# Rescheduling of the gate projection, the GRU output product and the gate-input delivery in the fused MoE and GRU kernel

A Trainium2 kernel in raw Bass, reviewed for correctness before it was run.

## The reference

~~~python
import numpy as np
import jax
import jax.numpy as jnp
def _softmax(x, axis=-1):
    return jax.nn.softmax(x, axis=axis)
def _gelu(x):
    return jax.nn.gelu(x, approximate=True)
def _silu(x):
    return jax.nn.silu(x)
def _sigmoid(x):
    return jax.nn.sigmoid(x)
def _layernorm(x, axis=-1, eps=1e-05):
    m = jnp.mean(x, axis=axis, keepdims=True)
    v = jnp.var(x, axis=axis, keepdims=True)
    return (x - m) / jnp.sqrt(v + eps)
def _scatter_add(tgt, idx, src, axis=0):
    return tgt.at[idx].add(src)
def _segment_sum(src, seg, n):
    return jax.ops.segment_sum(src, seg, n)
kernel_name = 'mk_cond_resid_d2_seqx_r4_f08289'
def setup_inputs(seed: int=0):
    np.random.seed(seed)
    _w = jnp.asarray
    def _rec_inputs():
        import jax
        import jax.numpy as jnp
        _rk = jax.random.key(seed)
        x = -0.0002928 + 1 * jax.random.normal(jax.random.fold_in(_rk, 1), (8, 512, 256), jnp.float32)
        _lenS = 512 - jax.random.randint(jax.random.fold_in(_rk, 7), (8,), 0, max(1, 512 // 4) + 1, jnp.int32)
        _lenS2 = 512 - jax.random.randint(jax.random.fold_in(_rk, 8), (8,), 0, max(1, 512 // 4) + 1, jnp.int32)
        cond_1024 = 0.0061147 + 1.02565 * jax.random.normal(jax.random.fold_in(_rk, 11), (8, 256), jnp.float32)
        return (x, cond_1024)
    x, cond_1024 = _rec_inputs()
    def _L0_cond_setup():
        import jax, jax.numpy as jnp
        import numpy as np
        D, HS, HE, E, K = (256, 512, 256, 8, 2)
        B, T = (4, 256)
        N_SHARED = 1
        key = jax.random.key(seed)
        ks = jax.random.split(key, 9)
        g = lambda k, shape, s: jax.random.normal(k, shape, jnp.float32) * s
        return {'x': g(ks[0], (B, T, D), 1.0), 't_emb': g(ks[1], (B, D), 1.0), 'router_W': g(ks[2], (2 * D, E), 0.01), 'router_bias': jnp.zeros((E,), jnp.float32), 'w1': g(ks[3], (D, HS), 0.02), 'w3': g(ks[4], (D, HS), 0.02), 'w2': g(ks[5], (HS, D), 0.02), 'W1e': g(ks[6], (E, D, HE), 0.02), 'W2e': g(ks[7], (E, HE, D), 0.02)}
    _L0_cond_all = _L0_cond_setup()
    _L0_cond_in = {k: v for k, v in _L0_cond_all.items() if k in ('router_W', 'router_bias', 'w1', 'w3', 'w2', 'W1e', 'W2e')}
    del _L0_cond_all
    def _L1_cond_setup():
        import jax, jax.numpy as jnp
        import numpy as np
        B, T, C = (64, 128, 256)
        key = jax.random.key(seed)
        ks = jax.random.split(key, 17)
        s_in = 1.0 / np.sqrt(C)
        def lin(kw, kb, fan_in):
            s = 1.0 / np.sqrt(fan_in)
            W = jax.random.uniform(kw, (C, fan_in), jnp.float32, -s, s)
            b = jax.random.uniform(kb, (C,), jnp.float32, -s, s)
            return (W, b)
        Wxz, bxz = lin(ks[0], ks[1], C)
        Whz, bhz = lin(ks[2], ks[3], C)
        Wxr, bxr = lin(ks[4], ks[5], C)
        Whr, bhr = lin(ks[6], ks[7], C)
        Wxh, bxh = lin(ks[8], ks[9], C)
        Whh, bhh = lin(ks[10], ks[11], C)
        Whq, bhq = lin(ks[12], ks[13], C)
        X = jax.random.normal(ks[14], (B, T, C), jnp.float32)
        h0 = jax.random.normal(ks[15], (B, C), jnp.float32)
        return {'X': X, 'h0': h0, 'Wxz': Wxz, 'bxz': bxz, 'Whz': Whz, 'bhz': bhz, 'Wxr': Wxr, 'bxr': bxr, 'Whr': Whr, 'bhr': bhr, 'Wxh': Wxh, 'bxh': bxh, 'Whh': Whh, 'bhh': bhh, 'Whq': Whq, 'bhq': bhq}
    _L1_cond_all = _L1_cond_setup()
    _L1_cond_in = {k: v for k, v in _L1_cond_all.items() if k in ('Wxz', 'bxz', 'Whz', 'bhz', 'Wxr', 'bxr', 'Whr', 'bhr', 'Wxh', 'bxh', 'Whh', 'bhh', 'Whq', 'bhq')}
    del _L1_cond_all
    return {'x': x, 'cond_1024': cond_1024, 'L0_cond_router_W': _L0_cond_in['router_W'], 'L0_cond_router_bias': _L0_cond_in['router_bias'], 'L0_cond_w1': _L0_cond_in['w1'], 'L0_cond_w3': _L0_cond_in['w3'], 'L0_cond_w2': _L0_cond_in['w2'], 'L0_cond_W1e': _L0_cond_in['W1e'], 'L0_cond_W2e': _L0_cond_in['W2e'], 'L1_cond_Wxz': _L1_cond_in['Wxz'], 'L1_cond_bxz': _L1_cond_in['bxz'], 'L1_cond_Whz': _L1_cond_in['Whz'], 'L1_cond_bhz': _L1_cond_in['bhz'], 'L1_cond_Wxr': _L1_cond_in['Wxr'], 'L1_cond_bxr': _L1_cond_in['bxr'], 'L1_cond_Whr': _L1_cond_in['Whr'], 'L1_cond_bhr': _L1_cond_in['bhr'], 'L1_cond_Wxh': _L1_cond_in['Wxh'], 'L1_cond_bxh': _L1_cond_in['bxh'], 'L1_cond_Whh': _L1_cond_in['Whh'], 'L1_cond_bhh': _L1_cond_in['bhh'], 'L1_cond_Whq': _L1_cond_in['Whq'], 'L1_cond_bhq': _L1_cond_in['bhq']}
def reference(x, cond_1024, L0_cond_router_W, L0_cond_router_bias, L0_cond_w1, L0_cond_w3, L0_cond_w2, L0_cond_W1e, L0_cond_W2e, L1_cond_Wxz, L1_cond_bxz, L1_cond_Whz, L1_cond_bhz, L1_cond_Wxr, L1_cond_bxr, L1_cond_Whr, L1_cond_bhr, L1_cond_Wxh, L1_cond_bxh, L1_cond_Whh, L1_cond_bhh, L1_cond_Whq, L1_cond_bhq):
    import jax
    import jax.numpy as jnp
    def _L0_cond_ref(x, t_emb, router_W, router_bias, w1, w3, w2, W1e, W2e):
        import jax, jax.numpy as jnp
        import numpy as np
        D, HS, HE, E, K = (256, 512, 256, 8, 2)
        B, T = (4, 256)
        N_SHARED = 1
        Bb, Tt, C = x.shape
        xf = x.reshape(-1, C)
        tf = jnp.broadcast_to(t_emb[:, None, :], (Bb, Tt, C)).reshape(-1, C)
        N = xf.shape[0]
        shared = jax.nn.silu(xf @ w1) * (xf @ w3) @ w2
        s = jax.nn.sigmoid((jnp.concatenate([xf, tf], axis=-1) @ router_W).astype(jnp.float32))
        sel_scores = s + router_bias
        _, topk_idx = jax.lax.top_k(sel_scores, K)
        s_sel = jnp.take_along_axis(s, topk_idx, axis=1)
        denom = s_sel.sum(axis=1, keepdims=True)
        gates = jnp.where(denom > 1e-09, s_sel / (denom + 1e-09), 1.0 / K).astype(x.dtype)
        combine = jnp.zeros((N, E), x.dtype).at[jnp.arange(N)[:, None], topk_idx].add(gates)
        h = jax.nn.gelu(jnp.einsum('nc,ech->enh', xf, W1e), approximate=False)
        y = jnp.einsum('enh,ehc->enc', h, W2e)
        routed = jnp.einsum('ne,enc->nc', combine, y)
        return ((shared + routed) / (N_SHARED + K)).reshape(Bb, Tt, C)
    def _L1_cond_ref(X, h0, Wxz, bxz, Whz, bhz, Wxr, bxr, Whr, bhr, Wxh, bxh, Whh, bhh, Whq, bhq):
        import jax, jax.numpy as jnp
        import numpy as np
        B, T, C = (64, 128, 256)
        Xz = jnp.einsum('btc,hc->tbh', X, Wxz) + bxz
        Xr = jnp.einsum('btc,hc->tbh', X, Wxr) + bxr
        Xh = jnp.einsum('btc,hc->tbh', X, Wxh) + bxh
        def step(H, xs):
            xz, xr, xh = xs
            Z = jax.nn.sigmoid(xz + H @ Whz.T + bhz)
            R = jax.nn.sigmoid(xr + H @ Whr.T + bhr)
            H_tilda = jnp.tanh(xh + R * H @ Whh.T + bhh)
            H_new = Z * H + (1.0 - Z) * H_tilda
            Y = H_new @ Whq.T + bhq
            return (H_new, Y)
        _, Ys = jax.lax.scan(step, h0, (Xz, Xr, Xh))
        return jnp.transpose(Ys, (1, 0, 2))
    x = x + _L0_cond_ref(x, cond_1024, L0_cond_router_W, L0_cond_router_bias, L0_cond_w1, L0_cond_w3, L0_cond_w2, L0_cond_W1e, L0_cond_W2e)
    x = x + _L1_cond_ref(x, cond_1024, L1_cond_Wxz, L1_cond_bxz, L1_cond_Whz, L1_cond_bhz, L1_cond_Wxr, L1_cond_bxr, L1_cond_Whr, L1_cond_bhr, L1_cond_Wxh, L1_cond_bxh, L1_cond_Whh, L1_cond_bhh, L1_cond_Whq, L1_cond_bhq)
    return x
_drawn_inputs = setup_inputs
def setup_inputs(seed=0):
    import zlib
    import numpy as np
    out = dict(_drawn_inputs(seed))
    spreads = {'L0_cond_router_bias': (0.0, 0.554)}
    factors = {'cond_1024': 2.983,
     'L0_cond_router_W': 8.0,
     'L0_cond_w1': 7.149,
     'L0_cond_w3': 7.03,
     'L0_cond_w2': 7.05,
     'L0_cond_W1e': 4.449,
     'L0_cond_W2e': 4.341,
     'L1_cond_bxz': 47.982,
     'L1_cond_Whz': 4.074,
     'L1_cond_bhz': 52.178,
     'L1_cond_Wxr': 40.356,
     'L1_cond_bxr': 64.0,
     'L1_cond_Whr': 64.0,
     'L1_cond_bhr': 64.0,
     'L1_cond_bxh': 20.631,
     'L1_cond_bhh': 21.956,
     'L1_cond_Whh': 3.397,
     'L1_cond_bhq': 5.762}
    for name, (base, spread) in spreads.items():
        noise = np.random.default_rng([zlib.crc32(name.encode()), seed]).standard_normal(out[name].shape)
        drawn = base * np.exp(spread * noise) if base else spread * noise
        out[name] = jnp.asarray(drawn.astype(out[name].dtype))
    for name, factor in factors.items():
        out[name] = (out[name] * factor).astype(out[name].dtype)
    return out
~~~

## The kernel before

This version passed the check below.

Parts that the change does not touch are left out, as marked.

~~~python
import concourse.bass as bass
from concourse import mybir
from contextlib import ExitStack
def moe_then_gru(nc, x, cond, router_w, router_b, w1, w3, w2, we1, we2,
                 wxz, bxz, whz, bhz, wxr, bxr, whr, bhr, wxh, bxh, whh, bhh, whq, bhq, out):
    F32 = mybir.dt.float32
    F32R = mybir.dt.float32r
    ALU = mybir.AluOpType
    ACT = mybir.ActivationFunctionType
    AX = mybir.AxisListType
    B, T, C = x.shape
    P = 128
    TS = P // B
    NT = T // TS
    KC = C // P
    HS = w1.shape[1]
    NE = we1.shape[0]
    HE = we1.shape[2]
    NSH = HS // P
    NUP = NSH + NE
    NDN = 1 + NE
    NG = 4
    GW = C // NG
    Q = 32
    NI = GW // Q
    GATES = 3
    RW = GATES * GW
    PAIR = 2 * P
    XRING = NT // 2
    FEW = 2
    TOP_K = 2
    SHARE = 1.0 / (1 + TOP_K)
    HALF = TS // 2
    AHEAD = 3
    ctx = ExitStack()
    with ctx:
        def sb(name, shape, dtype=F32):
            return ctx.enter_context(nc.sbuf_tensor(name, shape, dtype))
        def sem(name):
            return ctx.enter_context(nc.semaphore(name))
# ... lines 41 to 109 left out
        r_bank = ctx.enter_context(nc.psum_tensor("r_bank", [P, 512], F32))
        zc_bank = ctx.enter_context(nc.psum_tensor("zc_bank", [P, 512], F32))
        up_ps = [ctx.enter_context(nc.psum_tensor(f"up_ps{i}", [P, 512], F32)) for i in range(2)]
        dn_ps = [ctx.enter_context(nc.psum_tensor(f"dn_ps{i}", [P, 512], F32)) for i in range(2)]
        misc = ctx.enter_context(nc.psum_tensor("misc", [P, 512], F32))
        aux = ctx.enter_context(nc.psum_tensor("aux", [P, 512], F32))
        r_ps, z_ps, c_ps = r_bank[:, 0:GW], zc_bank[:, 0:GW], zc_bank[:, GW:2 * GW]
        tr_ps = [r_bank, zc_bank]
        by_group = nc.dram_tensor("gate_inputs_by_group", [NG, P, RW], F32, kind="Internal").ap()
# ... lines 119 to 156 left out
        xp_stored = [sem(f"xp_stored{q}") for q in range(2)]
        xs_first = sem("xs_first")
        xs_second = sem("xs_second")
        xs_step = [sem(f"xs_step{s}") for s in range(AHEAD)]
        bits_set = sem("bits_set")
        xs_zeroed = sem("xs_zeroed")
        seeded_r = sem("seeded_r")
        seeded_zc = sem("seeded_zc")
# ... lines 165 to 189 left out
        EARLY = 4
        WEIGHTS = [(0, "x", 0), (2, "x", 1), (4, "x", 2), (1, "h", 0), (3, "h", 1), (5, "h", 2), (6, "q", 0)]
        WSCALE = {"x": [1.0, 1.0, 1.0], "h": [1.0, 1.0, 0.5], "q": [1.0]}
        HEAD_TR = [("x", 0), ("x", 1), ("cond", 0)]
        ROUND_TR = [[], [], [("w", 0), ("w", 1)], [("w", 2)], [("w", 3), ("w", 4)], [("w", 5), ("w", 6)], [], []]
        GROUPS = HEAD_TR + sum(ROUND_TR, [])
        NTR = len(GROUPS)
        WEIGHTS_DONE = GROUPS.index(("w", len(WEIGHTS) - 1)) + 1
# ... lines 198 to 200 left out
        LDR, LDX, LDH = 16 * 3, 16 * 3, 16 * 4
        LDB = 16 * (2 * GATES + 1)
        COLS = [slice(i * GW, (i + 1) * GW) for i in range(GATES)]
        def w13_cols(half):
            return slice(half * HS // 2, (half + 1) * HS // 2)
        def in_round(e):
            sizes = [len(HEAD_TR)] + [len(r) for r in ROUND_TR]
            return range(sum(sizes[:e + 1]), sum(sizes[:e + 2]))
        def evacuate(m):
# ... lines 210 to 213 left out
            if kind == "cond":
                return condT[:, :, :].rearrange("p k t -> p (k t)"), src[:, 0:C], 1.0
            _, part, gate = WEIGHTS[i]
            s = WSCALE[part][gate]
            if part == "x":
                return wxT[:, :, :, COLS[gate]], src[:, 0:KC * C].rearrange("p (k j n) -> p k j n", k=KC, j=NG), s
            if part == "h":
                return whT[:, gate, :, :].rearrange("p k c -> p (k c)"), src[:, 0:KC * C], s
            return wqT[:, :, :].rearrange("p k c -> p (k c)"), src[:, 0:KC * C], s
        def sig(p):
            return first_sig if p == 0 else later_sig
        UNITS = [~0, ~1, ~2, ~3] + list(range(NE))
        NGR = 1 + NE
        UP_MM = 2 * KC * 3
        SPAN = 2 * TS
        FIRST_STEP = 7
        FIRST_R = SPAN - FIRST_STEP - TS
        NPAIR = NT // 2
        PIECES = 2
        PCOLS = GATES * C // PIECES
        PROJ1 = {2: (-2, 0, 0), 3: (-2, 0, 1), 4: (-2, 1, 0), 5: (-2, 1, 1), 18: (-1, 0, 0), 19: (-1, 0, 1), 20: (-1, 1, 0), 21: (-1, 1, 1)}
        X1_2 = {1: -2, 17: -1}
        OUT2 = {2: -4, 18: -3}
        LAST_DOWN2 = {0: -2, 16: -1}
        UP_ORDER = [SPAN - 1] + [r for r in range(SPAN - 1) if r not in OUT2 and r not in LAST_DOWN2]
        SHARED_UP = {3: 4, 6: 7, 8: 9, 10: 11, 12: 13, 24: 25, 26: 27, 28: 29}
        BOTH, EVEN_TILE, ODD_TILE = (0, 2), (0, 1), (1, 2)
        UP_GAP2, begin = {}, 0
        for r in UP_ORDER:
            end = begin + (3 if r in X1_2 else 5)
            UP_GAP2[r] = [(m, BOTH) for m in range(begin, end)]
            begin = end
            if r in SHARED_UP:
                halved = begin
                UP_GAP2[r].append((halved, EVEN_TILE))
                begin += 1
            elif r in SHARED_UP.values():
                UP_GAP2[r].append((halved, ODD_TILE))
        assert begin == len(UNITS) * UP_MM
        def chunks_of(g):
            return NSH if g == 0 else HE // P
        def in_slots(kind, i, tile, count):
            return [(kind, i, tile, part, 0, 2) for part in range(count)]
        FIRST_HALVES = [(0, k, h) for k in range(chunks_of(0)) for h in range(2)]
        NEXT_HALVES = [(g, k, h) for g in range(1, NGR - 1) for k in range(chunks_of(g)) for h in range(2)]
        DOWNS1 = {r: [] for r in range(SPAN)}
        GAP2 = {r: [] for r in range(SPAN)}
        def place_downs(r, tile, halves):
            for g, k in dict.fromkeys(half[:2] for half in halves):
                taken = [half[2] for half in halves if half[:2] == (g, k)]
                DOWNS1[r].append(("down", g, tile, k, taken[0], taken[-1] + 1))
        for base, here in ((22, 0), (6, -1)):
            for i in range(10):
                place_downs(base + i, here, NEXT_HALVES[3 * i:3 * i + 3])
        for early, here, later in ((15, 0, 0), (SPAN - 1, -1, 1)):
            place_downs(early, later, FIRST_HALVES[0:2])
            for i in range(2):
                place_downs((early + 1 + i) % SPAN, here, FIRST_HALVES[3 * i + 2:3 * i + 5])
        for r, tile in OUT2.items():
            GAP2[r] = in_slots("out", 0, tile, NI)
        for r, tile in LAST_DOWN2.items():
            GAP2[r] = in_slots("down", NE, tile, HE // P)
        ADD2 = {0: [(8, -2)], 1: [(0, -1)], 7: [(1, -1)], 8: [(2, -1)], 9: [(3, -1)], 11: [(4, -1)], 12: [(5, -1)], 13: [(6, -1)], 15: [(7, -1)],
                16: [(8, -1)], 17: [(0, 0)], 23: [(1, 0)], 24: [(2, 0)], 25: [(3, 0)], 27: [(4, 0)], 28: [(5, 0)], 29: [(6, 0)], 31: [(7, 0)]}
        UP_ACT2 = {3: 0, 6: 1, 8: 2, 10: 3, 13: 4, 15: 5, 20: 6, 22: 7, 24: 8, 26: 9, 28: 10, 31: 11}
        SILU1 = {4: 0, 7: 1, 9: 2, 11: 3}
        HIDDEN1 = {5: 0, 8: 1, 10: 2, 12: 3}
        HIDDEN_SOONER = (8, 10)
        UP_ACT2_FIRST = {9: 2, 12: 3, 15: 4, 18: 5, 20: 6, 23: 7, 25: 8, 27: 9, 29: 10, 31: 11}
        SILU1_FIRST = {10: 2, 13: 3}
        HIDDEN1_FIRST = {11: 2, 14: 3}
        def first_or(p, first, later):
            return first if p == 1 else later
        BIAS2 = {3: (0, -2), 5: (1, -2), 19: (0, -1), 21: (1, -1)}
        FINISH2 = {2: -4, 18: -3}
        BIASED1 = {3: -3, 19: -2}
        LATE_XT2 = {14: 0, 20: 1}
        X_HIGH2, X_LOW2 = 21, 22
        LOGITS2 = {15: (0, 0), 19: (0, 1), 21: (1, 0), 23: (1, 1)}
        BASE1, TANH1 = 24, 25
        ROUTE_AHEAD1 = [r for r in range(26, SPAN) for _ in range(2)]
        ROUTE1 = [0, 1, 2, 6, 13, 14, 15, 16, 17, 18, 20, 21]
        FIRST_UPS = 30
        UP_FIRST, begin = {}, FIRST_UPS
        for r in [r for r in range(FIRST_R, SPAN - 1) if r not in LAST_DOWN2]:
            end = begin + (3 if r in X1_2 else 5 if r in LOGITS2 or r in (12, 13, 14, 25, 29) else 6)
            UP_FIRST[r] = [(m, BOTH) for m in range(begin, end)]
            begin = end
        assert begin == len(UNITS) * UP_MM
        def ups_of(pair, r):
            return UP_FIRST.get(r, ()) if pair == 1 and FIRST_R <= r < SPAN - 1 else UP_GAP2.get(r, ()) if 0 <= pair < NPAIR else ()
        LATE_LOADS = NG * 2 * KC + 1
        def place_xT(t):
            return t if t < EARLY else EARLY + t % 4
        def pair_xT(p):
            at = place_xT(2 * p)
            return xT_all[:, at:at + 2, :, :].rearrange("p n k t -> p (n k t)")
        def x_of(t):
# ... lines 312 to 314 left out
        def down_bank(g):
            return dn_ps[0] if g % 2 == 1 or g == NE else dn_ps[1]
        def place_of(n, s):
            sp = s + TS * ((n + 1) % 2)
            return (n + 1) // 2 + (sp >= FIRST_STEP), (sp - FIRST_STEP) % SPAN
        def stages(n):
            return 0 <= n < NT, 0 <= n + 1 < NT, 0 <= n - 1 < NT
        def x1_bank(t):
            return misc if t % 2 == 0 else aux
        def last_bank(h):
            return misc if h else aux
        def iterations(body):
            for n in range(NT + 1):
# ... lines 328 to 330 left out
        def _(sp):
# ... lines 332 to 334 left out
            def load_gru(r, loaded):
                sp.dma_start(raw[r][:, :, :], gru_w[r].rearrange("(o p) c -> p o c", p=P)).then_inc(loaded, 16)
            load_x(0, slice(0, 1))
            for half in range(2):
                cols = w13_cols(half)
                sp.dma_start(w1_raw[:, :, cols], w1[:, cols].rearrange("(k p) h -> p k h", p=P)).then_inc(ld_w13[half][0], 16)
            def load_we1(i):
                some = slice(FEW * i, FEW * (i + 1))
                sp.dma_start(we1_raw[:, some], we1[some].rearrange("e (k p) h -> p e k h", p=P)).then_inc(ld_we1[i], 16)
            def load_we2(i):
                some = slice(FEW * i, FEW * (i + 1))
                sp.dma_start(we2_sb[:, some], we2[some].rearrange("e (k p) c -> p e k c", p=P)).then_inc(ld_we2[i], 16)
            load_x(1, slice(2, EARLY))
            sp.dma_start(rw_sb[:, :, :], router_w.rearrange("(k p) e -> p k e", p=P)).then_inc(ld_router, 16)
            sp.dma_start(cond_tok[:, :], cond.rearrange("b (a c) -> b a c", a=1).to_broadcast([B, TS, C])).then_inc(ld_router, 16)
# ... lines 350 to 353 left out
            load_we1(1)
            for r, part, _ in WEIGHTS:
                if part == "x":
                    load_gru(r, ld_gru_x)
            load_we1(2)
            load_we2(1)
            for r, part, _ in WEIGHTS:
                if part != "x":
                    load_gru(r, ld_gru_h)
            load_we1(3)
            load_we2(2)
            load_we2(3)
            sp.wait_ge(consts_ready, 1)
            for j in range(NG):
                sp.dma_start(h0_rows[Q * j:Q * j + B, :, :], cond[:, GW * j:GW * (j + 1)].rearrange("b (i q) -> b i q", i=NI)).then_inc(ld_h0, 16)
            for gate in range(GATES):
# ... lines 370 to 372 left out
            def load_late(t):
                for j in range(NG):
                    for b in range(2):
                        for k in range(KC):
                            src = x[b::2, t * TS:(t + 1) * TS, k * P + Q * j:k * P + Q * (j + 1)].rearrange("i t c -> t i c")
                            sp.dma_start(x_blocks[Q * j + TS * b:Q * j + TS * (b + 1), t % 2, k, :]
                                         .rearrange("t (i c) -> t i c", i=NG), src).then_inc(ld_late[t % 2], 16)
                sp.dma_start(x_of(t), x[:, t * TS:(t + 1) * TS, :]).then_inc(ld_late[t % 2], 16)
            load_late(EARLY)
            def store_inputs(t, q):
                groups = slice(q * NG // PIECES, (q + 1) * NG // PIECES)
                sp.wait_ge(xp_ready, PIECES * t + q + 1)
                sp.dma_start(by_group[groups, :, :].rearrange("j p c -> p j c"), xproj[:, groups, :]).then_inc(xp_stored[q], 16)
            def gate_rows(q, begin, end, done):
                for j in range(q * NG // PIECES, (q + 1) * NG // PIECES):
                    src = by_group[j, :, :].rearrange("(b t) c -> b t c", b=B)[:, begin:end, :]
                    sp.dma_start(xs[Q * j:Q * j + B, begin:end, :], src).then_inc(done, 16)
            def step_rows(s, q):
                for j in range(q * NG // PIECES, (q + 1) * NG // PIECES):
                    sp.dma_start(xs[Q * j:Q * j + B, s, :], xproj[s::TS, j, :]).then_inc(xs_step[s], 16)
            def deliver(t, q):
                sp.wait_ge(xp_ready, PIECES * t + q + 1)
                step_rows(0, q)
                store_inputs(t, q)
                for s in range(1, AHEAD):
                    step_rows(s, q)
            sp.wait_ge(xs_zeroed, 1)
            for q in range(PIECES):
                deliver(0, q)
            for q in range(PIECES):
                sp.wait_ge(xp_stored[q], 16)
                gate_rows(q, AHEAD, HALF, xs_first)
            for q in range(PIECES):
                gate_rows(q, HALF, TS, xs_second)
            load_late(EARLY + 1)
            sp.wait_ge(shared_ready, NSH)
            sp.wait_ge(we1_split, NE)
            def store_out(t):
                sp.wait_ge(y_ready, t + 1)
                sp.dma_start(out[:, t * TS:(t + 1) * TS, :], y_out[:, :]).then_inc(out_stored, 16)
            def store_last():
                for h in range(2):
                    cols = slice(h * P, (h + 1) * P)
                    sp.wait_ge(y_ready, NT + h)
                    sp.dma_start(out[:, (NT - 1) * TS:NT * TS, cols], y_out[:, cols]).then_inc(out_stored, 16)
            def body(n, scan, proj, outs):
                if n % 2 == 0 and n > 0:
                    store_out(n - 2)
                if proj:
                    sp.wait_ge(xs_second, 16 * NG * (n + 1))
                    sp.wait_ge(seeded_zc, TS * n + HALF)
                    for q in range(PIECES):
                        deliver(n + 1, q)
                    for q in range(PIECES):
                        sp.wait_ge(xp_stored[q], 16 * (n + 2))
                        gate_rows(q, AHEAD, HALF, xs_first)
                if n % 2 == 0 and 0 < n < NT:
                    store_out(n - 1)
                if proj:
                    sp.wait_ge(seeded_zc, TS * (n + 1))
                    for q in range(PIECES):
                        gate_rows(q, HALF, TS, xs_second)
                if n % 2 == 0 and n + EARLY + 2 < NT:
                    sp.wait_ge(late_xT_ready, n + 2)
                    load_late(n + EARLY + 2)
                    load_late(n + EARLY + 3)
            iterations(body)
            store_last()
            sp.wait_ge(out_stored, 16 * (NT + 1))
        @block.gpsimd
        def _(pool):
# ... lines 444 to 454 left out
            for r, w in ordered.items():
                for o in range(KC):
                    pool.tensor_copy(w[:, o, :].rearrange("p (i j c) -> p i j c", i=NI, j=NG),
                                     raw[r][:, o, :].rearrange("p (j i c) -> p i j c", j=NG, i=NI)).then_inc(ordered_done, 1)
            pool.wait_ge(tr_done, WEIGHTS_DONE)
            pool.memset(xs, 0.0).then_inc(xs_zeroed, 1)
        @block.scalar
        def _(act):
# ... lines 463 to 466 left out
            def take_round(e):
                for m in in_round(e):
                    if m % 2 == 0:
                        take(m)
            def score_tanh(i, tiles):
                act.wait_ge(logits_ready, i + 1)
                act.activation(score[:, tiles, :], logits[:, tiles, :], ACT.Tanh, scale=0.5).then_inc(score_ready, 1)
# ... lines 474 to 512 left out
            def keep_states(t):
                act.wait_ge(hT_ready, NI * (TS * (t + 1) + 1))
                if t > 0:
                    act.wait_ge(y_done, t)
                act.activation(yst[:, :, :].rearrange("p i (b t) -> p i b t", b=B),
                               hist[:, :, :, :, 1].rearrange("p t i b -> p i b t"), ACT.Copy).then_inc(yst_ready, 1)
            def keep_all_but_last():
# ... lines 520 to 545 left out
            consume_up(0, 3)
            score_tanh(0, slice(0, EARLY))
            for e in range(NE):
                consume_up(0, NSH + e)
# ... lines 550 to 558 left out
            consume_up(1, 1)
            act.wait_ge(xs_step[0], 16 * NG)
            seed_r(0, 0)
            seed_zc(0, 0)
            def body(n, scan, proj, outs):
                for s in range(TS):
                    p, r = place_of(n, s)
                    last = s + 1 == TS
                    after = (n, s + 1) if scan and not last else (n + 1, 0) if proj and last else None
                    if scan:
                        for i in range(NI):
                            if i == 0:
                                act.wait_ge(r_done, TS * n + s + 1)
                            act.activation(t_r[:, i, :], r_ps[:, i * Q:(i + 1) * Q], ACT.Tanh, scale=0.5).then_inc(tr_ready, 1)
                        act.wait_ge(z_done, TS * n + s + 1)
                        act.activation(t_z[:, :, :].rearrange("p i q -> p (i q)"), z_ps, ACT.Tanh, scale=0.5).then_inc(tz_ready, 1)
                    if after:
                        if after[1] < AHEAD:
                            act.wait_ge(xs_step[after[1]], 16 * NG * (after[0] + 1))
                        if after[1] == AHEAD:
                            act.wait_ge(xs_first, 16 * NG * (n + 1))
                        if after[1] == HALF:
                            act.wait_ge(xs_second, 16 * NG * (n + 1))
                        seed_r(*after)
                    if scan:
                        act.wait_ge(tz_ready, TS * n + s + 1)
                        act.activation(a_row[:, :, :], t_z[:, :, :], ACT.Copy, bias=0.5, scale=-0.5).then_inc(a_ready, 1)
                    if outs and n < NT and s == 0:
                        keep_states(n - 1)
                    if EARLY <= 2 * p + 2 < NT and r == TANH1:
                        score_tanh(p, slice(2 * p + 2, 2 * p + 4))
                    if scan:
                        for i in range(NI):
                            if i == 0:
                                act.wait_ge(c_done, TS * n + s + 1)
                            act.activation(t_h[:, i, :], c_ps[:, i * Q:(i + 1) * Q], ACT.Tanh, scale=-1.0).then_inc(th_ready, 1)
                    if (n, s) == (NT - 1, TS - 1):
                        keep_all_but_last()
                    if after:
                        seed_zc(*after)
                    if 0 <= p < NPAIR and r in first_or(p, UP_ACT2_FIRST, UP_ACT2):
                        consume_up(p, first_or(p, UP_ACT2_FIRST, UP_ACT2)[r])
                    if 0 < p + 1 < NPAIR and r == X_HIGH2:
                        split_x(p + 1)
                    if 0 < p <= NPAIR and r in X1_2:
                        copy_x1T(2 * p + X1_2[r])
            iterations(body)
        @block.vector
        def _(dve):
            chain = [0]
            def link(ins):
                chain[0] += 1
                ins.then_inc(dve_setup, 1)
                dve.wait_ge(dve_setup, chain[0])
            def over_tiles(a, tiles):
# ... lines 614 to 658 left out
            def gate_biases():
                dve.wait_ge(ld_bias, LDB)
                for gate in range(GATES):
                    x_part, h_part = (b[:, gate, :].rearrange("p (j n) -> p j n", j=NG) for b in (bias_x, bias_h))
                    dve.tensor_tensor(bias_rows[:, :, COLS[gate]], x_part, h_part, ALU.add).then_inc(bias_ready, 1)
            def shared_silu(p, u):
# ... lines 665 to 695 left out
            def add_bias(t, q):
                dve.wait_ge(xp_done, PIECES * t + q + 1)
                if t > 0:
                    dve.wait_ge(xp_stored[q], 16 * t)
# ... lines 700 to 702 left out
                dve.tensor_tensor(xproj[:, :, :].rearrange("p j c -> p (j c)")[:, cols], dn_ps[q][:, 0:PCOLS],
                                  bias_rows[:, :, :].rearrange("p j c -> p (j c)")[:, cols], ALU.add).then_inc(xp_ready, 1)
            def add_output_bias(t):
                dve.wait_ge(x1T_done, t + 1)
                dve.tensor_tensor(x_of(t), x_of(t), bias_q[:, :], ALU.add).then_inc(x1_biased, 1)
            def finish_out(t):
                dve.wait_ge(y_done, t + 1)
                dve.wait_ge(x1_biased, t + 1)
                if t > 0:
                    dve.wait_ge(out_stored, 16 * t)
                dve.tensor_tensor(y_out[:, :], aux[:, 0:C], x_of(t), ALU.add).then_inc(y_ready, 1)
            def finish_last():
                for i in range(NI):
# ... lines 716 to 726 left out
            def late_xT(t):
                dve.wait_ge(ld_late[t % 2], 16 * LATE_LOADS * ((t - EARLY) // 2 + 1))
                dve.transpose(xT_all[:, place_xT(t), :, :].rearrange("p k t -> p (k t)"),
                              x_blocks[:, t % 2, :, :].rearrange("p k t -> p (k t)")).then_inc(late_xT_ready, 1)
# ... lines 731 to 757 left out
            for e in range(2, NE):
# ... lines 759 to 763 left out
                if e == 5:
                    dve.wait_ge(ld_h0, 16 * NG)
                    link(dve.transpose(h0T[:, :, :].rearrange("p i q -> p (i q)"), h0_rows[:, :, :].rearrange("p i q -> p (i q)")))
                    for i in range(NI):
# ... lines 768 to 783 left out
            def late_routing(p, r):
# ... lines 785 to 792 left out
                if EARLY <= first_tile < NT:
                    ops = route(slice(first_tile, first_tile + 2))
                    assert len(ops) == len(ROUTE_AHEAD1) + len(ROUTE1)
                    for at, place in enumerate(places):
                        if place == r:
                            ops[before + at]()
            def body(n, scan, proj, outs):
                for s in range(TS):
                    old = hist[:, (s - 1) % TS, :, :, 1]
# ... lines 802 to 849 left out
        def _(pe):
            pe.wait_ge(zeros_ready, 1)
            def warm(count):
                for _ in range(count):
                    pe.matmul(aux[:, 0:P], zeros[:, :], zeros[:, :], start=True, stop=True).then_inc(warmed, 1)
            def transposes(m):
                kind, i = GROUPS[m]
# ... lines 857 to 872 left out
                for at, blk in enumerate(blocks):
                    last = pe.transpose(tr_ps[m % 2][:, at * P:(at + 1) * P], blk, ident[:, :])
                last.then_inc(tr_done, 1)
            def early_logits():
                pe.wait_ge(tr_act, 2)
# ... lines 878 to 880 left out
                for i in range(EARLY):
                    for k in range(KC):
                        last = product(misc, i * NE, NE, xT_all[:, i, k, :], rw_sb[:, k, :], k == 0, k == KC - 1)
                last.then_inc(logits_done, 1)
            def set_bits():
                pe.wait_ge(tr_act, (NTR + 1) // 2)
                pe.wait_ge(tr_dve, NTR // 2)
                for ps in (r_bank, zc_bank):
                    pe.matmul(ps[:, 0:2 * GW], zeros[:, :], zeros[:, 0:2 * GW], start=True, stop=True).then_inc(bits_set, 1)
            def product(ps, col, cols, lhsT, rhs, first, last):
                for j in reversed(range(NG)):
                    done = pe.matmul(ps[Q * j:Q * (j + 1), col:col + cols], lhsT[:, Q * j:Q * (j + 1)], rhs,
                                     start=first, stop=last, tile_position=(0, Q * j), skip_group_check=True)
                return done
            def up(p, m, tiles=(0, 2)):
# ... lines 896 to 914 left out
                else:
                    w = (we1_low if low_w else we1_high)[:, u, k, half * P:(half + 1) * P]
                begin, end = tiles
                done = pe.matmul(up_ps[place % 2][:, half * PAIR + begin * P:half * PAIR + end * P], w,
                                 (x_low if low_x else x_high)[:, p % 2, begin:end, k, :],
                                 start=(m % UP_MM == 0), stop=(m % (3 * KC) == 3 * KC - 1), skip_group_check=True)
                if m % UP_MM == UP_MM - 1:
                    done.then_inc(up_done, 1)
            def full_product(ps, cols, lhsT, rhs, first, last):
                return pe.matmul(ps[:, 0:cols], lhsT, rhs, start=first, stop=last, skip_group_check=True)
            def down(t, g, k, begin=0, end=2, full=False):
                cols = slice((t % 2) * P, (t % 2 + 1) * P)
                if k == 0 and begin == 0:
                    if g == 0 and t > 0:
                        pe.wait_ge(acc_done, turn(t - 1, NE - 2) + 1)
                    if g in (1, 2) and t > 0:
                        pe.wait_ge(xp_ready, PIECES * (t - 1) + g)
                    elif g == NE:
                        pe.wait_ge(acc_done, turn(t, NE - 1) + 1)
# ... lines 934 to 941 left out
                if g == 0:
                    if t % 2 == 0 and begin == 0:
                        pe.wait_ge(shared_ready, NSH * (t // 2) + k + 1)
                    lhsT, w = hid[:, k, cols], w2_sb[:, k, :]
                else:
                    lhsT, w = hid_e[:, g - 1, k, cols], we2_sb[:, g - 1, k, :]
                if full:
                    done = full_product(down_bank(g)[:, begin * P:], (end - begin) * P, lhsT, w[:, begin * P:end * P], k == 0 and begin == 0, k == chunks_of(g) - 1)
                else:
                    done = product(down_bank(g), begin * P, (end - begin) * P, lhsT, w[:, begin * P:end * P],
                                   k == 0 and begin == 0, k == chunks_of(g) - 1)
                if k == chunks_of(g) - 1 and end == 2:
                    done.then_inc(dn_done, 1)
            def transpose_x1(t):
                pe.wait_ge(acc_done, turn(t, NGR - 1) + 1)
                if t < 2:
                    pe.wait_ge(logits_ready, 1)
                if t >= EARLY - 2 and t % 2 == 0 and t + 2 < NT:
                    pe.wait_ge(logits_ready, t // 2 + 1)
                if t % 2 == 1 and t > 1:
# ... lines 962 to 964 left out
                done.then_inc(x1T_done, 1)
            def project(t, q, k, full=False):
                if k == 0:
                    if q == 1 and t + 1 < NT:
# ... lines 969 to 972 left out
                if full:
                    done = full_product(dn_ps[q], PCOLS, x1T[:, t % 2, k, :], rhs, k == 0, k == KC - 1)
                else:
                    done = product(dn_ps[q], 0, PCOLS, x1T[:, t % 2, k, :], rhs, k == 0, k == KC - 1)
                if k == KC - 1:
                    done.then_inc(xp_done, 1)
            def tile_logits(t, k):
                if k == 0:
                    pe.wait_ge(late_xT_ready, t - EARLY + 1)
                done = product(misc, t % 2 * NE, NE, xT_all[:, place_xT(t), k, :], rw_sb[:, k, :], k == 0, k == KC - 1)
                if t % 2 == 1 and k == KC - 1:
                    done.then_inc(logits_done, 1)
            def output(t, i):
                if i == 0:
                    pe.wait_ge(yst_ready, t + 1)
                    if t % 2 == 1 and t + 2 < NT:
                        pe.wait_ge(x1T_ready[1], (t + 3) // 2)
                    elif t == 0:
                        pe.wait_ge(x1T_ready[1], 1)
                    else:
                        pe.wait_ge(y_ready, t)
                done = product(aux, 0, C, yst[:, i, :], wqT[:, i, :], i == 0, i == NI - 1)
                if i == NI - 1:
                    done.then_inc(y_done, 1)
            def last_output():
                pe.wait_ge(y_ready, NT - 1)
                pe.wait_ge(yst_ready, NT)
                for h in range(2):
                    for i in range(NI):
                        pe.wait_ge(last_kept, i + 1)
                        done = product(last_bank(h), 0, P, yst[:, i, :], wqT[:, i, h * P:(h + 1) * P], i == 0, i == NI - 1)
                    done.then_inc(y_done, 1)
            def fill_up(p, r, scan):
                if r in PROJ1 and 0 <= 2 * p + PROJ1[r][0] < NT:
                    tile, q, k = PROJ1[r]
                    project(2 * p + tile, q, k)
                else:
                    downs = [(2 * p + tile, g, k, begin, end) for _, g, tile, k, begin, end in DOWNS1[r] if 0 <= 2 * p + tile < NT]
                    for piece in downs:
                        down(*piece)
                    if scan and not downs:
                        keep_busy()
            def fill_rest(p, r, scan):
                if r in X1_2 and 0 <= 2 * p + X1_2[r] < NT:
                    transpose_x1(2 * p + X1_2[r])
                pair = p + 1 if r == UP_ORDER[0] else p
                ups = ups_of(pair, r)
                for m, tiles in ups:
                    up(pair, m, tiles)
                for kind, g, tile, part, begin, end in GAP2[r]:
                    t = 2 * p + tile
                    if kind == "down" and 0 <= t < NT:
                        down(t, g, part, begin, end)
                    elif kind == "out" and 0 <= t < NT - 1:
                        output(t, part)
                if scan and r in UP_GAP2 and not ups:
                    keep_busy()
                if r in LOGITS2 and EARLY <= 2 * p + 2 + LOGITS2[r][0] < NT:
                    tile_logits(2 * p + 2 + LOGITS2[r][0], LOGITS2[r][1])
            def gate_product(ps, gate, lhsT, k):
                for j in reversed(range(NG)):
                    done = pe.matmul(ps[Q * j:Q * j + B, :], lhsT[:, k, :], whT[:, gate, k, j * GW:(j + 1) * GW], start=False,
                                     stop=(k == NI - 1), tile_position=(0, Q * j), skip_group_check=True)
                return done
            def keep_busy():
                pe.wait_ge(gelu_ready, NE * NPAIR - 1)
                for k in range(KC):
# ... lines 1040 to 1048 left out
            def first_unit():
                for half in range(2):
                    for low_w, low_x in ((0, 0), (0, 1), (1, 0)):
                        for k in range(KC):
                            if k == 0 and not low_w and not low_x:
                                if half == 0:
                                    pe.wait_ge(x_high_ready, 1)
# ... lines 1056 to 1061 left out
                            done = pe.matmul(up_ps[0][:, half * PAIR:(half + 1) * PAIR], w, (x_low if low_x else x_high)[:, 0, :, k, :],
                                             start=(half == 0 and k == 0 and not low_w and not low_x),
                                             stop=(k == KC - 1 and low_w == 1), skip_group_check=True)
                done.then_inc(up_done, 1)
# ... lines 1066 to 1077 left out
            for e in range(NE):
                unit(0, NSH + e)
                downs = [(0, e)]
                for at in range(max(len(ROUND_TR[e]), len(downs))):
                    if at < len(ROUND_TR[e]):
                        transposes(m)
                        m += 1
                    if at < len(downs):
                        whole_down(*downs[at])
            for k in range(NSH // 2):
                down(1, 0, k, full=True)
# ... lines 1089 to 1092 left out
            for m in range(UP_MM // 2):
                up(1, m)
            for q in range(PIECES):
                for k in range(KC):
                    project(0, q, k, full=True)
            for m in range(UP_MM // 2, 2 * UP_MM):
                up(1, m)
            set_bits()
            for r in range(6, FIRST_R):
                for _, g, tile, k, begin, end in DOWNS1[r]:
                    down(2 + tile, g, k, begin, end, full=True)
            for m in range(2 * UP_MM, FIRST_UPS):
                up(1, m)
            def body(n, scan, proj, outs):
                for s in range(TS):
                    hT = hist[:, (s - 1) % TS, :, :, 1]
# ... lines 1109 to 1132 left out
_INS = ['x', 'cond_1024', 'L0_cond_router_W', 'L0_cond_router_bias', 'L0_cond_w1', 'L0_cond_w3', 'L0_cond_w2',
# ... lines 1134 to 1136 left out
def kernel(**inputs):
# ... lines 1138 to 1142 left out
    for name in _INS:
        a = np.ascontiguousarray(inputs[name])
        arrays[f"in_{name}"] = a
        args.append(nc.dram_tensor(f"in_{name}", a.shape, mybir.dt.from_np(a.dtype), kind="ExternalInput").ap())
    args.append(nc.dram_tensor("out_0", arrays["in_x"].shape, mybir.dt.float32, kind="ExternalOutput").ap())
# ... lines 1148 to 1151 left out
~~~

## The change

The change shortens the path from a projected tile to the scan that consumes it. The first projection piece now finishes within one step slot, so its bias add, store and reload start earlier. After tile 0, the per-step row copies from `xproj` are replaced by one reload of steps 0 to 7 through DRAM. The output product is split into column halves over two slots, with the finish moved after the second, and the first pair's up-projection schedule is rebalanced to fit.

~~~diff
--- before.py
+++ after.py
@@ -230,11 +230,14 @@
         FIRST_R = SPAN - FIRST_STEP - TS
         NPAIR = NT // 2
         PIECES = 2
         PCOLS = GATES * C // PIECES
-        PROJ1 = {2: (-2, 0, 0), 3: (-2, 0, 1), 4: (-2, 1, 0), 5: (-2, 1, 1), 18: (-1, 0, 0), 19: (-1, 0, 1), 20: (-1, 1, 0), 21: (-1, 1, 1)}
+        PROJ1 = {2: (-2, 0, 0), 3: (-2, 1, 0), 4: (-2, 1, 1), 18: (-1, 0, 0), 19: (-1, 1, 0), 20: (-1, 1, 1)}
+        PROJ2 = {2: (-2, 0, 1), 18: (-1, 0, 1)}
         X1_2 = {1: -2, 17: -1}
         OUT2 = {2: -4, 18: -3}
+        OUT1 = {5: -4, 21: -3}
+        OUT2_PARTS, OUT1_PARTS = [(0, 1, 2)], [(0, 0, 1), (1, 0, 2)]
         LAST_DOWN2 = {0: -2, 16: -1}
         UP_ORDER = [SPAN - 1] + [r for r in range(SPAN - 1) if r not in OUT2 and r not in LAST_DOWN2]
         SHARED_UP = {3: 4, 6: 7, 8: 9, 10: 11, 12: 13, 24: 25, 26: 27, 28: 29}
         BOTH, EVEN_TILE, ODD_TILE = (0, 2), (0, 1), (1, 2)
@@ -269,35 +272,35 @@
             place_downs(early, later, FIRST_HALVES[0:2])
             for i in range(2):
                 place_downs((early + 1 + i) % SPAN, here, FIRST_HALVES[3 * i + 2:3 * i + 5])
         for r, tile in OUT2.items():
-            GAP2[r] = in_slots("out", 0, tile, NI)
+            GAP2[r] = [("out", 0, tile, *part) for part in OUT2_PARTS]
         for r, tile in LAST_DOWN2.items():
             GAP2[r] = in_slots("down", NE, tile, HE // P)
         ADD2 = {0: [(8, -2)], 1: [(0, -1)], 7: [(1, -1)], 8: [(2, -1)], 9: [(3, -1)], 11: [(4, -1)], 12: [(5, -1)], 13: [(6, -1)], 15: [(7, -1)],
                 16: [(8, -1)], 17: [(0, 0)], 23: [(1, 0)], 24: [(2, 0)], 25: [(3, 0)], 27: [(4, 0)], 28: [(5, 0)], 29: [(6, 0)], 31: [(7, 0)]}
         UP_ACT2 = {3: 0, 6: 1, 8: 2, 10: 3, 13: 4, 15: 5, 20: 6, 22: 7, 24: 8, 26: 9, 28: 10, 31: 11}
         SILU1 = {4: 0, 7: 1, 9: 2, 11: 3}
         HIDDEN1 = {5: 0, 8: 1, 10: 2, 12: 3}
         HIDDEN_SOONER = (8, 10)
-        UP_ACT2_FIRST = {9: 2, 12: 3, 15: 4, 18: 5, 20: 6, 23: 7, 25: 8, 27: 9, 29: 10, 31: 11}
-        SILU1_FIRST = {10: 2, 13: 3}
-        HIDDEN1_FIRST = {11: 2, 14: 3}
+        UP_ACT2_FIRST = {9: 2, 11: 3, 15: 4, 18: 5, 20: 6, 23: 7, 25: 8, 27: 9, 29: 10, 31: 11}
+        SILU1_FIRST = {10: 2, 12: 3}
+        HIDDEN1_FIRST = {11: 2, 13: 3}
         def first_or(p, first, later):
             return first if p == 1 else later
-        BIAS2 = {3: (0, -2), 5: (1, -2), 19: (0, -1), 21: (1, -1)}
-        FINISH2 = {2: -4, 18: -3}
+        BIAS2 = {2: (0, -2), 4: (1, -2), 18: (0, -1), 20: (1, -1)}
+        FINISH2 = {5: -4, 21: -3}
         BIASED1 = {3: -3, 19: -2}
-        LATE_XT2 = {14: 0, 20: 1}
+        LATE_XT2 = {14: 0, 19: 1}
         X_HIGH2, X_LOW2 = 21, 22
         LOGITS2 = {15: (0, 0), 19: (0, 1), 21: (1, 0), 23: (1, 1)}
         BASE1, TANH1 = 24, 25
         ROUTE_AHEAD1 = [r for r in range(26, SPAN) for _ in range(2)]
         ROUTE1 = [0, 1, 2, 6, 13, 14, 15, 16, 17, 18, 20, 21]
-        FIRST_UPS = 30
+        FIRST_UPS = 34
         UP_FIRST, begin = {}, FIRST_UPS
-        for r in [r for r in range(FIRST_R, SPAN - 1) if r not in LAST_DOWN2]:
-            end = begin + (3 if r in X1_2 else 5 if r in LOGITS2 or r in (12, 13, 14, 25, 29) else 6)
+        for r in [r for r in range(FIRST_R, SPAN - 1) if r not in LAST_DOWN2 and r not in PROJ2]:
+            end = begin + (3 if r in X1_2 else 5 if r in LOGITS2 or r in (12, 13, 14) else 6)
             UP_FIRST[r] = [(m, BOTH) for m in range(begin, end)]
             begin = end
         assert begin == len(UNITS) * UP_MM
         def ups_of(pair, r):
@@ -389,17 +392,15 @@
                     sp.dma_start(xs[Q * j:Q * j + B, begin:end, :], src).then_inc(done, 16)
             def step_rows(s, q):
                 for j in range(q * NG // PIECES, (q + 1) * NG // PIECES):
                     sp.dma_start(xs[Q * j:Q * j + B, s, :], xproj[s::TS, j, :]).then_inc(xs_step[s], 16)
-            def deliver(t, q):
-                sp.wait_ge(xp_ready, PIECES * t + q + 1)
+            sp.wait_ge(xs_zeroed, 1)
+            for q in range(PIECES):
+                sp.wait_ge(xp_ready, q + 1)
                 step_rows(0, q)
-                store_inputs(t, q)
+                store_inputs(0, q)
                 for s in range(1, AHEAD):
                     step_rows(s, q)
-            sp.wait_ge(xs_zeroed, 1)
-            for q in range(PIECES):
-                deliver(0, q)
             for q in range(PIECES):
                 sp.wait_ge(xp_stored[q], 16)
                 gate_rows(q, AHEAD, HALF, xs_first)
             for q in range(PIECES):
@@ -419,14 +420,14 @@
                 if n % 2 == 0 and n > 0:
                     store_out(n - 2)
                 if proj:
                     sp.wait_ge(xs_second, 16 * NG * (n + 1))
+                    for q in range(PIECES):
+                        store_inputs(n + 1, q)
                     sp.wait_ge(seeded_zc, TS * n + HALF)
                     for q in range(PIECES):
-                        deliver(n + 1, q)
-                    for q in range(PIECES):
                         sp.wait_ge(xp_stored[q], 16 * (n + 2))
-                        gate_rows(q, AHEAD, HALF, xs_first)
+                        gate_rows(q, 0, HALF, xs_first)
                 if n % 2 == 0 and 0 < n < NT:
                     store_out(n - 1)
                 if proj:
                     sp.wait_ge(seeded_zc, TS * (n + 1))
@@ -572,22 +573,22 @@
                             act.activation(t_r[:, i, :], r_ps[:, i * Q:(i + 1) * Q], ACT.Tanh, scale=0.5).then_inc(tr_ready, 1)
                         act.wait_ge(z_done, TS * n + s + 1)
                         act.activation(t_z[:, :, :].rearrange("p i q -> p (i q)"), z_ps, ACT.Tanh, scale=0.5).then_inc(tz_ready, 1)
                     if after:
-                        if after[1] < AHEAD:
-                            act.wait_ge(xs_step[after[1]], 16 * NG * (after[0] + 1))
-                        if after[1] == AHEAD:
-                            act.wait_ge(xs_first, 16 * NG * (n + 1))
-                        if after[1] == HALF:
+                        if n == 0 and 0 < s + 1 < AHEAD:
+                            act.wait_ge(xs_step[s + 1], 16 * NG)
+                        if n == 0 and s + 1 == AHEAD:
+                            act.wait_ge(xs_first, 16 * NG)
+                        if s + 1 == HALF:
                             act.wait_ge(xs_second, 16 * NG * (n + 1))
+                        if last:
+                            act.wait_ge(xs_first, 16 * NG * (n + 2))
                         seed_r(*after)
                     if scan:
                         act.wait_ge(tz_ready, TS * n + s + 1)
                         act.activation(a_row[:, :, :], t_z[:, :, :], ACT.Copy, bias=0.5, scale=-0.5).then_inc(a_ready, 1)
                     if outs and n < NT and s == 0:
                         keep_states(n - 1)
-                    if EARLY <= 2 * p + 2 < NT and r == TANH1:
-                        score_tanh(p, slice(2 * p + 2, 2 * p + 4))
                     if scan:
                         for i in range(NI):
                             if i == 0:
                                 act.wait_ge(c_done, TS * n + s + 1)
@@ -597,8 +598,10 @@
                     if after:
                         seed_zc(*after)
                     if 0 <= p < NPAIR and r in first_or(p, UP_ACT2_FIRST, UP_ACT2):
                         consume_up(p, first_or(p, UP_ACT2_FIRST, UP_ACT2)[r])
+                    if EARLY <= 2 * p + 2 < NT and r == TANH1:
+                        score_tanh(p, slice(2 * p + 2, 2 * p + 4))
                     if 0 < p + 1 < NPAIR and r == X_HIGH2:
                         split_x(p + 1)
                     if 0 < p <= NPAIR and r in X1_2:
                         copy_x1T(2 * p + X1_2[r])
@@ -981,19 +984,20 @@
                     pe.wait_ge(late_xT_ready, t - EARLY + 1)
                 done = product(misc, t % 2 * NE, NE, xT_all[:, place_xT(t), k, :], rw_sb[:, k, :], k == 0, k == KC - 1)
                 if t % 2 == 1 and k == KC - 1:
                     done.then_inc(logits_done, 1)
-            def output(t, i):
-                if i == 0:
+            def output(t, i, begin, end):
+                opens = (i, begin, end) == OUT2_PARTS[0]
+                if opens:
                     pe.wait_ge(yst_ready, t + 1)
                     if t % 2 == 1 and t + 2 < NT:
                         pe.wait_ge(x1T_ready[1], (t + 3) // 2)
                     elif t == 0:
                         pe.wait_ge(x1T_ready[1], 1)
                     else:
                         pe.wait_ge(y_ready, t)
-                done = product(aux, 0, C, yst[:, i, :], wqT[:, i, :], i == 0, i == NI - 1)
-                if i == NI - 1:
+                done = product(aux, begin * P, (end - begin) * P, yst[:, i, :], wqT[:, i, begin * P:end * P], opens, i == NI - 1)
+                if (i, begin, end) == OUT1_PARTS[-1]:
                     done.then_inc(y_done, 1)
             def last_output():
                 pe.wait_ge(y_ready, NT - 1)
                 pe.wait_ge(yst_ready, NT)
@@ -1009,23 +1013,30 @@
                 else:
                     downs = [(2 * p + tile, g, k, begin, end) for _, g, tile, k, begin, end in DOWNS1[r] if 0 <= 2 * p + tile < NT]
                     for piece in downs:
                         down(*piece)
-                    if scan and not downs:
+                    outs = r in OUT1 and 0 <= 2 * p + OUT1[r] < NT - 1
+                    if outs:
+                        for part in OUT1_PARTS:
+                            output(2 * p + OUT1[r], *part)
+                    if scan and not downs and not outs and not (r in OUT1 and 2 * p + OUT1[r] < 0):
                         keep_busy()
             def fill_rest(p, r, scan):
                 if r in X1_2 and 0 <= 2 * p + X1_2[r] < NT:
                     transpose_x1(2 * p + X1_2[r])
                 pair = p + 1 if r == UP_ORDER[0] else p
                 ups = ups_of(pair, r)
                 for m, tiles in ups:
                     up(pair, m, tiles)
+                if r in PROJ2 and 0 <= 2 * p + PROJ2[r][0] < NT:
+                    tile, q, k = PROJ2[r]
+                    project(2 * p + tile, q, k)
                 for kind, g, tile, part, begin, end in GAP2[r]:
                     t = 2 * p + tile
                     if kind == "down" and 0 <= t < NT:
                         down(t, g, part, begin, end)
                     elif kind == "out" and 0 <= t < NT - 1:
-                        output(t, part)
+                        output(t, part, begin, end)
                 if scan and r in UP_GAP2 and not ups:
                     keep_busy()
                 if r in LOGITS2 and EARLY <= 2 * p + 2 + LOGITS2[r][0] < NT:
                     tile_logits(2 * p + 2 + LOGITS2[r][0], LOGITS2[r][1])
~~~

## The check

The check is the build for the chip, then a run in the instruction-level simulator with its race detector on. The run must end, and the outputs must be finite and agree with the reference within bounds. The ways it can end:

A. it passes
B. a data race: two accesses to the same memory (SBUF, PSUM or DRAM) that nothing orders, a PSUM bank conflict among them
C. a semaphore race: a wait that different increments can meet, or an increment or clear that is not ordered with a wait and can change what the wait sees
D. deadlock or hang: instructions wait on each other for ever, whether the build finds the cycle, the simulator stops, or the run times out
E. NaN or inf turns up in an output or on the way
F. wrong values: finite, but they differ from the reference by more than the check allows
G. a read of memory that was never written or still holds another tile's data, or an access out of bounds
H. the build refuses the kernel: no space, an operand or instruction that the hardware rules do not allow, or a check of the builder such as low-precision accumulation
I. the chip stops the program with an error

## The review, before the run

Slots first. `place_of` maps r=0..8 to n=2p-3, s=r+7, and r=9..24 to n=2p-2, s=r-9. Tile n+1 is therefore projected at s=9 to 11, and output n-1 runs at s=9 and s=12.

**`xs` rows.**
- Steps 0 to 7 of tile n+1 are now all written by `gate_rows(q, 0, HALF, xs_first)`, after `seeded_zc >= TS*n+HALF`. Seeds (n,0) to (n,7) have therefore read the old rows.
- Each tile adds 4×16=64 to `xs_first`. ACT waits 64 at n=0, step 3, then `16*NG*(n+2)` on the last step.
- Tile n+2's copies come only after later seeds, so they cannot help meet that wait.
- `xs_step` stays at 64 and is waited on in ACT only for tile 0.

**`by_group` reuse.**
- `store_inputs(n+1, q)` now precedes the `seeded_zc` wait.
- Second-half reads are covered by `xs_second >= 64(n+1)`.
- First-half reads are covered through `xp_ready`. DVE adds that bias at s=9 or 11, after steps whose seeds followed ACT's `xs_first` wait. The order is transitive but complete.
- The reload waits on `xp_stored[q] >= 16*(n+2)`.

**`xproj` reuse.** `add_bias(t, q)` waits `xp_stored[q] >= 16*t`. Tile 0's direct row reads are ordered through ACT's three `xs_step` waits before seeds 0 to 2.

**`dn_ps`.**
- Piece 0 runs k=0 in `fill_up` and k=1 in `fill_rest` of r=2. The `BIAS2` add at r=2 waits `xp_done`. `LAST_DOWN2` and `ADD2` at r=0 already use this pattern.
- Nothing else writes `dn_ps[0]` before `down` g=1 at r=6, which waits `xp_ready`.
- Piece 1 moves to r=3. The shared add that frees `dn_ps[1]` is at r=1.

**`aux` accumulation.**
- Part (0,1,2) opens with start on columns 128–255. By the Trainium skill's PSUM page, this clears written-bits for the whole bank in each written quadrant.
- Part (0,0,1), without start, therefore overwrites, and (1,0,2) adds to both halves. `down` already splits halves this way.
- Between r=2 and r=5, or 18 and 21, no x1 transpose uses `aux`. The odd one is at r=17, and the opening part waits `x1T_ready[1]` or `y_ready`.
- In `output`, `y_done` rises once per tile, on (1,0,2). `finish_out` moved to r=5/21 with it.
- `yst` is rewritten only after `y_done >= t`.

**SP order.** On even n, `store_out(n-1)` now waits until s=12, but the first-half reload is issued before it. Each `finish_out` finds its preceding store already issued. No cycle.

**First pair.**
- The slots sum to 12×6+7×5+3=110, and 34+110=144, so the assertion holds.
- Unit 3 ends at m=47 in r=11 and is consumed at r=11.
- Unit 4 opens at m=48 in r=11 after hidden 2 in DVE's first gap. Unit 5 opens at m=60 in r=13 after hidden 3. The old schedule had the same-slot dependency at r=14.
- Units 6 to 11 open after their bank's earlier unit is consumed.

**`keep_busy`.** Its `gelu_ready` wait would hang early on. At p=1, r=21 the new negative-tile condition blocks it. At r=18 `UP_GAP2` has no entry.

**Smaller moves.** `late_xT` at r=19 still precedes the logits at r=21. `score_tanh`, now at the end of r=25, precedes routing at r=26. Numerics are unchanged, since each output column still adds i=0 then i=1.

**Least trusted place.** The omitted lines of `add_bias` deserve the least trust. An `xs_step` wait there that grows with t would hang from t=2. The visible code does not need one, and a bias-ready wait is the likelier content. The longer transitive protection of `by_group` comes second.

Chances: A 82%, B 5%, C 2%, D 6%, E 1%, F 2%, G 1%, H 1%, I 0%.

Forecast: A

## The result

The version passed the check. It also gave the right result on a Trainium2 chip.

## An earlier try

An earlier version of this change deadlocked:

~~~text
DeadlockException: Deadlock detected!
simulate(): machine quiescent with 33 timeline(s) still parked — deadlock:
  core 0 I-1512: parked on SemWait { wait: SyncWait { sync_type: semaphore, id: 170, ant_name: Some("c_done"), wait_mode: sem_ge_imm, wait_value: Some(13), wait_reg: None }, receive_overhead_ns: 8 }
  core 0 I-1513: parked on DeviceAcquire { device: Engine { engine: Activation, component: WAIT_STAGE }, role: OTHER, parts: DeviceParts { mask: 65535, mode: 0 } }
  core 0 I-1515: parked on DeviceAcquire { device: Engine { engine: Activation, component: WAIT_STAGE }, role: OTHER, parts: DeviceParts { mask: 65535, mode: 0 } }
  core 0 I-1517: parked on DeviceAcquire { device: Engine { engine: Activation, component: WAIT_STAGE }, role: OTHER, parts: DeviceParts { mask: 65535, mode: 0 } }
  core 0 I-1519: parked on DeviceAcquire { device: Engine { engine: Activation, component: WAIT_STAGE }, role: OTHER, parts: DeviceParts { mask: 65535, mode: 0 } }
  core 0 I-1520: parked on DeviceAcquire { device: Engine { engine: Activation, component: WAIT_STAGE }, role: OTHER, parts: DeviceParts { mask: 65535, mode: 0 } }
[cut]
~~~

From that version to this one:

~~~diff
--- before.py
+++ after.py
@@ -1012,19 +1012,19 @@
                     project(2 * p + tile, q, k)
                 else:
                     downs = [(2 * p + tile, g, k, begin, end) for _, g, tile, k, begin, end in DOWNS1[r] if 0 <= 2 * p + tile < NT]
                     for piece in downs:
                         down(*piece)
                     outs = r in OUT1 and 0 <= 2 * p + OUT1[r] < NT - 1
                     if outs:
                         for part in OUT1_PARTS:
                             output(2 * p + OUT1[r], *part)
-                    if scan and not downs and not outs:
+                    if scan and not downs and not outs and not (r in OUT1 and 2 * p + OUT1[r] < 0):
                         keep_busy()
             def fill_rest(p, r, scan):
                 if r in X1_2 and 0 <= 2 * p + X1_2[r] < NT:
                     transpose_x1(2 * p + X1_2[r])
                 pair = p + 1 if r == UP_ORDER[0] else p
                 ups = ups_of(pair, r)
                 for m, tiles in ups:
                     up(pair, m, tiles)
                 if r in PROJ2 and 0 <= 2 * p + PROJ2[r][0] < NT:
~~~

## Which parts matter

Each of these was run through the same check:

- the change without its part at lines 282 to 299 (from `UP_ACT2_FIRST = {9: 2, 12: 3, 15: 4, 18: 5, 20: 6, 23: 7, 25: 8, 27: 9`) of the kernel before: deadlocked ("DeadlockException: Deadlock detected! / simulate(): machine quiescent with 17 timeline(s) still parked — deadlock: /   core 0 I-10027: parked on SemWait { wait: SyncWait { sync_type: semaphore, id: 180, ant_name: Some("y_done"), wait_mode: sem_ge_imm, wait_value: Some(1), wait_reg: None }, receive_overhead_ns: 11 }")
- the change without its part at lines 393 to 582 (from `def deliver(t, q):`) of the kernel before: passed the check

## Why

The order of the step slots decides this change. C is 256, T is 512 and B is 8, so `TS` is 16, `NT` is 32 and `NPAIR` is 16.

**The slot the projection left (r=5 and r=21).** `fill_up` runs `keep_busy` where a scan step has no other filler. `keep_busy` begins with `pe.wait_ge(gelu_ready, NE * NPAIR - 1)`, which is 127.
- `PROJ1` no longer holds r=21, `DOWNS1[21]` is empty, and `OUT1` gives tile 2p-3. At n=0, s=12, `place_of` gives p=1, r=21, so the tile is -1 and no output runs.
- The earlier try called `keep_busy` there. It stopped with ACT parked on `c_done` at 13, which is `TS * n + s + 1` for n=0, s=12.
- On ACT, the `c_done` wait of that step stands before that step's `consume_up` and before every later one. On PE, `fill_up` runs within the same step. PE would wait at step 12 for a count of 127, which only ACT's later `consume_up` calls can complete, and ACT waits for PE's 13th `c_done`.
- PE's own parked line is cut, and the PE body and the lines that raise `gelu_ready` are left out, so those two links are inferred. The one-line addition `not (r in OUT1 and 2 * p + OUT1[r] < 0)` decides: with it the check passes.
- This is the only scan slot it guards. At r=5 the tile is -2 for p=1, where n is -1 and there is no scan.

**The finish follows the last part of the product.** In `output`, `y_done` now rises only on `OUT1_PARTS[-1]`, at r=5 or r=21; `last_output` still raises it for the last tile. `FINISH2 = {5: -4, 21: -3}` moves with it.
- The run that restored lines 282 to 299 put `FINISH2` back at r=2 and r=18 and stopped on `y_done` at 1.
- For tile 0, r=2 is p=2, n=1, s=9, where `finish_out(0)` would wait on DVE. The raise comes on PE at r=5, s=12, three scan steps later, and those steps need DVE.
- The parked line names no engine. The other wait for 1 in the printed code, `keep_states(1)` on ACT, comes only at n=2.
- That part also restored the first-pair schedule, `BIAS2` and `LATE_XT2`. `FINISH2` explains the wait; whether any of the others would fail alone was not run.

**`aux` across two slots.** Only part (0,1,2) opens with start. Part (0,0,1) has no start, so it overwrites columns whose bits were just cleared, and (1,0,2) adds to both halves. Had (0,0,1) carried start as well, it would have cleared the bits of columns 128–255 (the Trainium skill's page on PSUM), and i=1 would have replaced i=0 there. That slip was not run.

**Delivery through DRAM.** For tiles after 0, steps 0 to 7 of `xs` are written after `seeded_zc >= TS*n + HALF`, so all their readers are done. ACT waits `xs_first` at `16 * NG * (n + 2)` before the next tile's first seed. The store of `by_group` rests on `xs_second` and, through `xp_ready`, on steps that ACT ran after its `xs_first` wait. The run without lines 393 to 582 also passed, so the other parts do not depend on this one.

**First pair.** Twenty slots carry 110 matmuls: twelve of 6, seven of 5 and one of 3. With `FIRST_UPS = 34` they reach 144, as the assertion requires.

**Not settled.** The lines of `add_bias`, `project` and `transpose_x1` that are left out were not seen. At n=31, `keep_busy` runs at r=3 and r=4 while `aux` holds an open sum for tile 30; `fill_rest` also calls it at r=3 and r=4 of n=29 and at r=19 and r=20 of n=30, where the pair has no up-projections left and tiles 28 and 29 are open. Its output bank is left out, and the clean result is the evidence there. Moving `score_tanh` was not run on its own.

## On a chip

The version also gave the right result on a Trainium2 chip, so little stays open. The skill's PSUM page says that written-bits persist from earlier kernels and that bank collisions raise an error on silicon; one correct run shows that neither spoiled the result that time, but not every timing.

## The review in hindsight

The forecast was right. Two of its steps are the ones the runs confirm. "At p=1, r=21 the new negative-tile condition blocks it" names the very slot where the earlier try stopped. "`finish_out` moved to r=5/21 with it" names the pairing whose removal stopped on `y_done`.

One real gap: under `aux` the review says "no x1 transpose uses `aux`" between the opening and closing slots, and stops there. `keep_busy` also issues PE work between those slots. At n=31 the projection tile would be 32, so r=3 and r=4 fall through to `keep_busy` while tile 30's sum is open. Its output bank is in lines left out, so this should have been listed among the doubtful places.

The review put its least trust in `add_bias` and a growing `xs_step` wait. That was a fair reading of missing lines, and it proved harmless.

## What to carry to other kernels

When work leaves a schedule slot, check what the fallback path does there on the first and last trips: a filler with a wait meant for the end of the kernel deadlocked an early step. When a completion signal moves to a later slot, check whether a waiter left at the old slot holds up work that the signal itself needs; here the run that put the waiter back at the old slot, with other parts, stopped on that signal. When a PSUM sum is split into column parts, check in each bank and 32-partition quadrant that no later start flag clears the written-bits of a part that still has products to add, as the skill's PSUM page explains.
